# A change to a kernel

A Trainium2 kernel in raw Bass. Each change is traced through the code before it is run; then its result is given, and at the end why.

## The inputs

The reference program's inputs, by name, type and shape:

~~~text
x: float32 [16, 128, 256]
ctx_1024: float32 [16, 128, 256]
L0_attn_rkv_w: float32 [1536, 256]
L0_attn_out_w: float32 [256, 512]
L0_attn_time_decay: float32 [256]
L0_attn_time_first: float32 [256]
L0_attn_time_decay_rev: float32 [256]
L0_attn_time_first_rev: float32 [256]
L0_xattn_Wq: float32 [256, 256]
L0_xattn_bq: float32 [256]
L0_xattn_Wk: float32 [256, 256]
L0_xattn_bk: float32 [256]
L0_xattn_Wv: float32 [256, 256]
L0_xattn_bv: float32 [256]
L0_xattn_Wo: float32 [256, 256]
L0_xattn_bo: float32 [256]
L0_ffn_w_q: float32 [1024, 256]
L0_ffn_w_k: float32 [256, 256]
L0_ffn_w_v: float32 [256, 256]
L0_ffn_w_o: float32 [256, 1024]
L0_ffn_g1: float32 [256]
L0_ffn_g2: float32 [256]
L0_ffn_w_gate: float32 [8, 256]
L0_ffn_w1: float32 [8, 896, 256]
L0_ffn_w3: float32 [8, 896, 256]
L0_ffn_w2: float32 [8, 256, 896]
~~~

## The kernel

This version passes the check below. Parts that the changes do not touch are left out, as marked.

~~~python
from contextlib import ExitStack
import numpy as np
import concourse.bass as bass
from concourse import mybir
F32 = mybir.dt.float32
I32 = mybir.dt.int32
BF16 = mybir.dt.bfloat16
ALU = mybir.AluOpType
ACT = mybir.ActivationFunctionType
AX = mybir.AxisListType
P = 128
B, S, D = 16, 128, 256
TOK = B * S
DC = D // P
# ... lines 15 to 21 left out
E, FFN = 8, 896
# ... lines 23 to 29 stand in the diff
JOB = TILES * P
MAGIC = 12582912.0
# ... lines 32 to 37 left out
class Steps:
    def __init__(self, eng, sem):
        self.eng, self.sem, self.start, self.base, self.at = eng, sem, 0, 0, 0
    def did(self, ins):
        ins.then_inc(self.sem, 1)
        self.at += 1
    def wait(self):
        self.eng.wait_ge(self.sem, self.base + self.at)
    def turn(self, i, per):
        self.base, self.at = self.start + i * per, 0
    def done(self, turns, per):
        assert self.at == per, f"{self.at} steps a turn, not {per}"
        self.start += turns * per
        self.base, self.at = self.start, 0
# ... lines 52 to 57 left out
class Shared:
    def __init__(self, nc, t, out, top):
        self.nc, self.t, self.out, self.top = nc, t, out, top
# ... lines 61 to 70 stand in the diff
        self.normed_d = dram("normed_d", (TOK, D))
        self.expert_d = dram("expert_d", (SORTED, D))
        self.banks = top.enter_context(nc.psum_tensor("banks", [P, 8, 512], F32))
        self.consts = self.buffer(top, "consts", [C_END])
        self.ident = self.consts[:, C_ID:C_ID + P]
        self.magic = self.buffer(top, "magic", [1])
        self.minus_half = self.buffer(top, "minus_half", [4])
        self.logits = self.buffer(top, "logits", [B, E])
        self.ident16 = self.buffer(top, "ident16", [P], BF16)
# ... lines 80 to 86 left out
        self.attend_loads = self.semaphore("attend_loads")
        self.cross_inputs = ExitStack()
        self.cross_w = [self.buffer(self.cross_inputs, n, [DC, D]) for n in ("w_q", "w_k", "w_v", "w_o")]
        self.bqk = self.buffer(self.cross_inputs, "bqk", [2 * DC])
        self.bias_rows = self.buffer(self.cross_inputs, "bias_rows", [2, D])
# ... lines 92 to 97 stand in the diff
        self.x_turned = [self.buffer(self.mix_inputs, f"x_turned{d}", [DC, TOK]) for d in range(2)]
# ... lines 99 to 103 left out
        self.s_fill = self.semaphore("s_fill")
        self.s_held = self.semaphore("s_held")
    def semaphore(self, name):
        return self.top.enter_context(self.nc.semaphore(name))
    def buffer(self, stack, name, shape, dt=F32):
        return stack.enter_context(self.nc.sbuf_tensor(name, [P] + shape, dt))
    def begin(self, sp, stage):
        sp.sem_inc(self.begins[stage], 1)
    def load_mix_inputs(self, sp):
        t = self.t
        for src, dst in ((t["rkv_t"], self.w_rkv), (t["x_fwd_t"], self.x_turned[0]), (t["x_bwd_t"], self.x_turned[1]),
                         (t["out_t"], self.w_out)):
            sp.dma_start(dst[:, :, :], src.rearrange("(c p) n -> p c n", p=P)).then_inc(self.mix_loads, 16)
    def load_cross_weights(self, sp):
        t = self.t
        for n, dst in zip(("wq", "wk", "wv", "wo"), self.cross_w):
            sp.dma_start(dst[:, :, :], t[n].rearrange("(c p) n -> p c n", p=P)).then_inc(self.cross_loads, 16)
# ... lines 121 to 123 left out
    def load_cross_rows(self, sp, j, n):
# ... lines 125 to 150 stand in the diff
    pool_clipped = k.semaphore("pool_clipped")
# ... lines 152 to 246 stand in the diff
            for a in range(DVE_TILES):
                last = dve.tensor_scalar(level[j][:, a, :], level[j][:, a, :], stat[j][:, LOW, a:a + 1],
                                         stat[j][:, HIGH, a:a + 1], ALU.max, ALU.min)
            last.then_inc(clipped, 1)
        dve.tensor_copy(k.ident16[:, :], k.ident).then_inc(k.s_fill, 1)
# ... lines 252 to 258 stand in the diff
            for a in range(TILES):
# ... lines 260 to 282 stand in the diff
                last = pool.tensor_scalar(level[j][:, a, :], level[j][:, a, :], stat[j][:, LOW, a:a + 1],
                                          stat[j][:, HIGH, a:a + 1], ALU.max, ALU.min)
            last.then_inc(pool_clipped, 1)
# ... lines 286 to 302 stand in the diff
                    pe.wait_ge(bank_read, n * BANKS_JOB + b + 1)
# ... lines 304 to 316 stand in the diff
def mix_stage(k):
    nc, t, banks = k.nc, k.t, k.banks
# ... lines 319 to 357 left out
    def in_groups(emit, eng, st=None, per=None):
# ... lines 359 to 371 left out
    def sync(sp):
# ... lines 373 to 375 left out
        def element(g, more):
            if more:
                sp.wait_ge(mix_var, g + 2)
                load_group(g + 1)
            sp.wait_ge(mix_normed, g + 1)
            sp.dma_start(k.mixed_d[bass.ds(g * GT, GT), :].rearrange("(b p) n -> p b n", p=P),
                         k.mixed[:, :, :]).then_inc(mix_stored, 16)
        sp.sem_inc(mix_stored, 16)
# ... lines 384 to 387 left out
        with sp.Fori(0, GROUPS - 1) as g:
            element(g, True)
# ... lines 390 to 395 stand in the diff
    def tensor(pe):
        pe.wait_ge(small_loads, 32)
        pe.wait_ge(k.mix_loads, 16 * 4)
        def project(g, u, n, wait=True):
# ... lines 400 to 417 left out
        def step(u, n, g, is_first, is_last):
            if u < 2 or not is_last:
                project(g + (u + 2) // UNITS, (u + 2) % UNITS, n + 2)
            if u == 1 and not is_first:
                project_out(g - 1)
# ... lines 423 to 426 left out
    def scalar(act):
        st = k.steps["act"]
        def begin(u, n):
# ... lines 430 to 442 left out
        def step(u, n, g, is_first, is_last):
            if u < 2 or not is_last:
                begin((u + 2) % UNITS, n + 2)
# ... lines 446 to 452 left out
    def gpsimd(pool):
        st = k.steps["pool"]
# ... lines 455 to 473 left out
        def scale(g):
            pool.wait_ge(mix_var, g + 2)
            pool.tensor_tensor(ln_scale[:, :], ln_eps[:, :], k.minus_half[:, 0:GB], ALU.pow).then_inc(mix_scale, 1)
        def step(u, n, g, is_first, is_last):
            if u < 3 or not is_last:
                new_parts((u + 1) % UNITS, n + 1)
            add_old(u, n)
            if u == 2 and not is_first:
                scale(g - 1)
# ... lines 483 to 489 left out
    def vector(dve):
        st = k.steps["dve"]
# ... lines 492 to 516 left out
        def finish(u, n):
# ... lines 518 to 525 left out
            to = y[:, u, :, :] if u < DC else y[:, u, :, ::-1]
# ... lines 527 to 550 left out
        def step(u, n, g, is_first, is_last):
            scans(u, n)
            if u < 2 or not is_last:
                gaps((u + 2) % UNITS, n + 2)
            if u == 3 and not is_first:
                norm_rows(g - 1)
            if u == 1 and not is_first:
                dve.wait_ge(mix_out, g)
            if u or not is_first:
                finish((u - 1) % UNITS, n - 1)
            if u == 2 and not is_first:
                norm(g - 1)
# ... lines 563 to 580 left out
def norm_stats(k, dve, st, stats, mean, eps, rows):
    st.did(dve.bn_stats(stats, rows))
    st.wait()
    dve.sem_inc(k.s_held, 1)
# ... lines 585 to 587 left out
def cross_stage(k):
    nc, t, banks = k.nc, k.t, k.banks
# ... lines 590 to 595 stand in the diff
        spread = [k.buffer(own, f"spread{h}", [HALF, S]) for h in range(2)]
# ... lines 597 to 604 left out
        joined = [k.buffer(own, f"joined{j}", [D]) for j in range(2)]
# ... lines 606 to 611 stand in the diff
    qk_read = k.semaphore("qk_read")
# ... lines 613 to 623 left out
    heads_turned = k.semaphore("heads_turned")
    heads_t_ready = k.semaphore("heads_t_ready")
# ... lines 626 to 629 left out
    k.cross_stored = [k.semaphore(f"cross_stored{j}") for j in range(2)]
    LOADS = 7
    TURNS = B // 2
# ... lines 633 to 665 stand in the diff
        pe.sem_inc(scores_ready, 2)
        pe.sem_inc(probs_turned, 4)
        def front(j, n, i, begin=False):
            pe.wait_ge(rows_in[j], 32 * i + 32)
            if not begin:
                pe.wait_ge(heads_t_ready, n)
# ... lines 672 to 692 left out
        def scores(j, h, n, begin=False):
# ... lines 694 to 718 left out
                last.then_inc(heads_summed, 1)
# ... lines 720 to 725 stand in the diff
            last.then_inc(heads_turned, 1)
        def join(j, n, more):
            pe.wait_ge(heads_t_ready, n + 2)
            pe.wait_ge(v_read, n + 1 + more)
# ... lines 730 to 736 stand in the diff
            turn_probs(0, n)
            if prev:
# ... lines 739 to 762 stand in the diff
                               bias=bqk[:, DC + c:DC + c + 1])
            for c in range(DC):
                last = act.activation(q_t[j][:, c, :], banks[:, QK, c * P:(c + 1) * P], ACT.Identity,
                                      bias=bqk[:, c:c + 1])
            last.then_inc(qk_read, 1)
        def soften(h, n):
            act.wait_ge(scores_read, 2 * n + h + 1)
            act.activation(probs[h][:, :, :], probs[h][:, :, :], ACT.Exp, scale=float(XK) ** -0.5).then_inc(exp_ready, 1)
        def collect(h, n):
            for m in range(2):
                act.wait_ge(probs_turned, 4 * n + 2 * h + m + 5)
                act.copy(probs_t[h][:, 4 * m:4 * m + 4, :], banks[:, PROBS_T + m, :].rearrange(
                    "p (a s) -> p a s", a=4)).then_inc(probs_t_ready, 1)
        def back(j, n):
# ... lines 777 to 796 stand in the diff
        head_mask = k.consts[:, C_HEAD:C_HEAD + HALF]
# ... lines 798 to 802 left out
        def add_bias(j, n, i, begin=False):
            pool.wait_ge(rows_in[j], 32 * i + 32)
            if not begin:
                pool.wait_ge(joined_read, n)
            pool.tensor_tensor(x_bias[j][:, :], x_in[j][:, :], bias_rows[:, 1, :], ALU.add).then_inc(bias_added, 1)
# ... lines 808 to 814 stand in the diff
                add_bias(1 - j, n + 1, i + 1, not prev)
                spread_keys(1 - j, 0, n + 1)
                spread_keys(1 - j, 1, n + 1)
        add_bias(0, 0, 0, True)
        for h in range(2):
# ... lines 820 to 825 stand in the diff
            dve.wait_ge(v_ready, n + 1)
            dve.tensor_tensor(v_ones[j][:, :, 0:XK], banks[:, V, 0:D].rearrange("p (h d) -> p h d", h=XH),
                              bias_rows[:, 0, :].rearrange("p (h d) -> p h d", h=XH), ALU.add).then_inc(v_read, 1)
        def peaks(h, n):
# ... lines 830 to 834 left out
            dve.tensor_tensor(probs[h][:, :, :], chunk, wide(peak[h][:, :], S), ALU.subtract).then_inc(scores_read, 1)
# ... lines 836 to 842 left out
        def join(j, n, i):
# ... lines 844 to 848 left out
            dve.wait_ge(cross_scale, n + 1)
# ... lines 850 to 861 stand in the diff
        dve.wait_ge(k.cross_loads, 16 * LOADS)
        dve.sem_inc(joined_read, 1)
# ... lines 864 to 873 stand in the diff
def attend_stage(k):
    nc, t, banks = k.nc, k.t, k.banks
# ... lines 876 to 880 left out
    k.expert_loads = k.semaphore("expert_loads")
# ... lines 882 to 913 left out
    LOADS, TURNS = 6, B // 2
    TURN, Q, KV, PROBS_T, Q_T = 0, 1, 3, 4, 6
    MAX, MIN, SCALE, INV, BASE, LOW, HIGH, TMP = range(8)
    HALF_HD = HD // 2
    def in_steps(emit, eng, st=None, per=None):
        emit(0, 0, -1, False, 2)
        if st:
            st.done(1, st.at)
        with eng.Fori(0, TURNS - 2) as i:
            if st:
                st.turn(i, per)
            for j in (1, 0):
                emit(j, 2 * i + 2 - j, i, True, 2)
        if st:
            st.done(TURNS - 2, per)
        for j, n, more in ((1, B - 3, 2), (0, B - 2, 1), (1, B - 1, 0)):
            emit(j, n, (n - 1) // 2, True, more)
    def sync(sp):
        k.begin(sp, "attend")
        def load(dst, sem, n):
            sp.dma_start(dst[:, :], k.crossed_d[bass.ds(n * S, S), :]).then_inc(sem, 16)
        def load_row(j, n, begin=False):
# ... lines 936 to 938 left out
        def load_expert(j, n, i):
# ... lines 940 to 946 stand in the diff
            for src, dst in ((hidden, k.hidden_d), (normed, k.normed_d)):
                sp.dma_start(dst[bass.ds(n * S, S), :], src[j][:, :]).then_inc(attend_stored[j], 16)
            if res:
                load(row_res[j], res_loaded[j], n + 2)
            if rows:
                load_row(1 - j, n + 5)
        sp.dma_start(k.level_steps[:, :, :], k.steps_d.rearrange("m p a -> p m a")).then_inc(k.expert_loads, 16)
        for j in range(2):
            sp.sem_inc(attend_stored[j], 32)
# ... lines 956 to 976 left out
        def project(n, begin=False):
# ... lines 978 to 1062 left out
    def scalar(act):
        act.wait_ge(k.begins["attend"], 1)
        act.wait_ge(k.attend_loads, 16 * LOADS)
        def take_x(n):
            act.wait_ge(s["xn_turned"], n + 1)
            act.copy(xn_t[:, :, :], banks[:, TURN, 0:D].rearrange("p (c s) -> p c s", c=DC)).then_inc(s["xn_t_ready"], 1)
        def round_kv(j, n):
            act.wait_ge(s["kv_scaled"], n + 1)
            for a in range(2 * KVH):
                last = act.activation(kvq[j][:, a, :], banks[:, KV, a * HD:(a + 1) * HD], ACT.Identity,
                                      bias=k.magic[:, :], scale=kv_stat[:, INV, a:a + 1])
# ... lines 1074 to 1105 left out
        def step(j, n, i, prev, more):
            if more:
                take_x(n + 1)
            soften(n)
            if more:
                round_kv(1 - j, n + 1)
            take_probs(n)
            if more:
                take_q(n + 1)
            take_outputs(n)
            if prev:
                take_hn(n - 1)
            if more:
                take_k(n + 1)
            if prev:
                take_logits(n - 1)
# ... lines 1122 to 1128 left out
    def gpsimd(pool):
# ... lines 1130 to 1134 left out
        def scale(a, name, n):
            pool.wait_ge(s[name + "_var"], n + 1)
            pool.tensor_tensor(rms[a][:, 2:3], rms[a][:, 1:2], k.minus_half[:, 0:1], ALU.pow).then_inc(s[name + "_scale"], 1)
        def step(j, n, i, prev, more):
            pool.wait_ge(s["share_ready"], n + 1)
            pool.tensor_tensor(probs[:, :, :], probs[:, :, :], wide(share[:, :], S), ALU.mult).then_inc(s["probs_ready"], 1)
            if more:
                rotate(n + 1)
            if prev:
                scale(1, "hn", n - 1)
            if more == 2:
                scale(0, "xn", n + 2)
# ... lines 1147 to 1152 left out
        st = k.steps["dve"]
# ... lines 1154 to 1247 left out
        def step(j, n, i, prev, more):
            mask_scores(n)
            if more:
                kv_stats(n + 1)
            shares(n)
            if more:
                rotate_q(n + 1)
                kv_finish(1 - j, n + 1)
            if prev:
                h_stats(1 - j, n - 1, i)
            if more == 2:
                x_stats(j, n + 2, i + 2 - j)
            if prev:
                h_norm(1 - j, n - 1)
            if more == 2:
                x_norm(j, n + 2)
# ... lines 1264 to 1277 left out
    nc, t, banks = k.nc, k.t, k.banks
# ... lines 1279 to 1283 left out
        both = k.buffer(own, "both", [B, E])
# ... lines 1285 to 1290 left out
        before = k.buffer(own, "before", [E, B])
# ... lines 1292 to 1331 left out
        st = k.steps["dve"]
        iota = each(k.consts[:, C_IOTA:C_IOTA + E], B)
        def step(ins):
            st.did(ins)
            st.wait()
# ... lines 1337 to 1348 left out
        step(dve.scalar_tensor_tensor(out=other[:, :, :], in0=chosen[0][:, :, :], scalar=LOWEST, in1=less[:, :, :],
                                      op0=ALU.mult, op1=ALU.add))
# ... lines 1351 to 1369 left out
        step(dve.scalar_tensor_tensor(out=a[:, SHIFT, :], in0=a[:, BEGIN, :], scalar=float(ROWS), in1=before[:, :, 0],
                                      op0=ALU.mult, op1=ALU.subtract))
# ... lines 1372 to 1379 left out
        step(dve.scalar_tensor_tensor(out=lane[:, :, :], in0=block_of[:, :, :], scalar=-float(ROWS), in1=sums[:, :, :],
                                      op0=ALU.mult, op1=ALU.add))
# ... lines 1382 to 1395 left out
def experts_stage(k):
    nc, t, banks = k.nc, k.t, k.banks
# ... lines 1398 to 1424 left out
    UP, TURN, Y = 0, 4, 6
    TURNS = BLOCKS // 2
    assert BLOCKS % 2
    AHEAD = 4
    def in_steps(emit, eng):
        emit(0, 0, 0, False, 2)
        with eng.Fori(0, TURNS - 1) as i:
            for j in (1, 0):
                emit(j, 2 * i + 2 - j, i, True, 2)
        emit(1, BLOCKS - 2, TURNS - 1, True, 1)
        emit(0, BLOCKS - 1, TURNS - 1, True, 0)
# ... lines 1436 to 1441 left out
        def store(j, n):
            sp.wait_ge(y_ready, n + 3)
            sp.dma_start(k.expert_d[bass.ds(n * ROWS, ROWS), :], y[j][:, :]).then_inc(expert_stored[j], 16)
# ... lines 1445 to 1479 left out
        def step(j, n, i, prev, more):
            expert = expert_of(n)
            last_expert = expert_of(n - 1) if prev else None
            pe.wait_ge(parts_ready, n + 1)
            for f in range(FC):
                up_product(j, n, f, expert)
                if prev:
                    down_product(1 - j, n - 1, f, last_expert)
                if more and f == 1:
                    turn(1 - j, n + 1, i + 1 if prev else 0)
# ... lines 1490 to 1498 left out
    def scalar(act):
# ... lines 1500 to 1506 left out
        def first_chunk(j, n, f):
            act.wait_ge(up_summed, FC * n + f + 1)
            at, _ = bank(j, f)
            for m in range(2):
                last = act.activation(chunk[slot(j, f)][:, m, :], banks[:, at, m * D:m * D + ROWS], ACT.Copy,
                                      scale=steps[j][:, m, f * DC:f * DC + 1])
# ... lines 1513 to 1520 left out
        def step(j, n, i, prev, more):
            for f in range(FC):
                first_chunk(j, n, f)
                if f:
                    soften(j, n, f - 1)
                if more and f == 2:
                    take_rows(1 - j, n + 1)
            soften(j, n, FC - 1)
            if prev:
                take_y(1 - j, n - 1, i)
# ... lines 1531 to 1536 left out
    def vector(dve):
        def second_chunk(j, n, f):
# ... lines 1539 to 1541 left out
            at, _ = bank(j, f)
# ... lines 1543 to 1550 left out
        def step(j, n, i, prev, more):
            for f in range(FC):
                second_chunk(j, n, f)
                if f:
                    multiply(j, n, f - 1)
            multiply(j, n, FC - 1)
# ... lines 1557 to 1559 left out
        def gather(j, n, begin=False):
# ... lines 1561 to 1567 left out
        def split(j, n, begin=False):
# ... lines 1569 to 1578 left out
        def step(j, n, i, prev, more):
            if more == 2:
                gather(j, n + 2)
            if more:
                split(1 - j, n + 1, not prev)
# ... lines 1584 to 1590 left out
def finish_stage(k):
    nc, t = k.nc, k.t
    GROUP = 4
    N_GROUPS = B // GROUP
    with ExitStack() as own:
# ... lines 1596 to 1601 left out
        scale = k.buffer(own, "finish_scale", [GROUP])
# ... lines 1603 to 1606 left out
    finish_scale = k.semaphore("finish_scale")
# ... lines 1608 to 1634 left out
    def vector(dve):
        st = k.steps["dve"]
# ... lines 1637 to 1641 left out
        for g in range(N_GROUPS):
            tiles = range(GROUP * g, GROUP * (g + 1))
# ... lines 1644 to 1671 left out
def decoder_layer(nc, t, out):
    with ExitStack() as top:
        k = Shared(nc, t, out, top)
        stages = [stage(k) for stage in STAGES]
        steps = {eng: k.semaphore(f"{eng}_steps") for eng in ("dve", "act", "pool")}
# ... lines 1677 to 1726 left out
def laid_out(x, ctx_1024, L0_attn_rkv_w, L0_attn_out_w, L0_attn_time_decay, L0_attn_time_first,
# ... lines 1728 to 1730 left out
    def columns(*vectors):
        return np.concatenate([v.reshape(-1, P) for v in vectors]).T
    qkv = np.concatenate([L0_ffn_w_q, L0_ffn_w_k, L0_ffn_w_v])
    tiles = [qkv.reshape(-1, P, DC, P).transpose(1, 2, 0, 3).reshape(P, -1, P),
# ... lines 1735 to 1744 stand in the diff
        "x_fwd_t": x.reshape(TOK, D).T,
        "x_bwd_t": x[:, ::-1].reshape(TOK, D).T,
        "ctx_t": ctx_1024.reshape(TOK, D).T,
# ... lines 1748 to 1770 left out
~~~

## The check

Each version is built for the chip and then run in the instruction-level simulator with its race detector on. The run must end, and the outputs must be finite and agree with the reference within bounds. A version can fail by a data race, a semaphore race, a deadlock, NaN or inf, wrong values, a read of memory that it has not written, or a refusal by the build. The simulator fills memory that was never written with NaN and refuses most reads of bytes that still belong to an earlier tile.

## Change 1, to the kernel above

~~~diff
--- before.py
+++ after.py
@@ -23,7 +23,8 @@
 FC = FFN // P
 LEVELS = 15.0
 TILES = 14
-JOBS = 27
+NUMBERS = 3 + E
+WHOLES = 2 * E
 ROWS = P
 BLOCKS = (2 * TOK + E * (ROWS - 1)) // ROWS
 SORTED = BLOCKS * ROWS
@@ -61,10 +62,9 @@
         self.steps = {}
         def dram(name, shape, dt=F32):
             return nc.dram_tensor(name, shape, dt, kind="Internal").ap()
-        self.attend_w_d = dram("attend_w_d", (3, P, JOB))
-        self.levels_d = dram("levels_d", (2 * E, P, JOB), BF16)
-        self.steps_d = dram("steps_d", (2 * E, P, TILES))
-        self.down_d = dram("down_d", (E, P, JOB))
+        self.numbers_d = dram("numbers_d", (NUMBERS, P, JOB))
+        self.levels_d = dram("levels_d", (WHOLES, P, JOB), BF16)
+        self.steps_d = dram("steps_d", (WHOLES, P, TILES))
         self.mixed_d = dram("mixed_d", (TOK, D))
         self.crossed_d = dram("crossed_d", (TOK, D))
         self.hidden_d = dram("hidden_d", (TOK, D))
@@ -92,6 +92,8 @@
         self.x_in = [self.buffer(self.cross_inputs, f"x_in{j}", [D]) for j in range(2)]
         self.ctx_t = [self.buffer(self.cross_inputs, f"ctx_t{j}", [DC, S]) for j in range(2)]
         self.mixed = self.buffer(self.cross_inputs, "mixed", [GB, D])
+        self.whole_raw = [self.buffer(self.cross_inputs, f"whole_raw{j}", [TILES, P]) for j in range(2)]
+        self.whole_in = [self.semaphore(f"whole_in{j}") for j in range(2)]
         self.cross_loads = self.semaphore("cross_loads")
         self.rows_in = [self.semaphore(f"rows_in{j}") for j in range(2)]
         self.mix_inputs = ExitStack()
@@ -125,26 +127,42 @@
         sp.dma_start(self.x_in[j][:, :], self.mixed_d[bass.ds(n * S, S), :]).then_inc(self.rows_in[j], 16)
         sp.dma_start(self.ctx_t[j][:, :, :], self.t["ctx_t"].rearrange("(c p) n -> p c n", p=P)[
             :, :, bass.ds(n * S, S)]).then_inc(self.rows_in[j], 16)
+    def load_whole(self, sp, j, n):
+        sp.dma_start(self.whole_raw[j][:, :, :], self.t["weight_jobs"][bass.ds(NUMBERS + n, 1)].rearrange(
+            "o p (a b) -> (o p) a b", a=TILES)).then_inc(self.whole_in[j], 16)
     def load_attend_weights(self, sp):
         t = self.t
         for m in range(3):
             sp.dma_start(self.attend_w[:, TILES * m:TILES * (m + 1), :],
-                         self.attend_w_d[m].rearrange("p (a b) -> p a b", a=TILES)).then_inc(self.attend_loads, 16)
+                         self.numbers_d[m].rearrange("p (a b) -> p a b", a=TILES)).then_inc(self.attend_loads, 16)
         sp.dma_start(self.gate_w[:, :, :], t["gate_t"].rearrange("(c p) e -> p c e", p=P)).then_inc(self.attend_loads, 16)
         for m in range(2):
             sp.dma_start(self.gains[:, m, :], t["rows"][2 + m:3 + m, :].to_broadcast([P, D])).then_inc(self.attend_loads, 16)
+MAX, MIN, SCALE, INV, BASE, LOW, HIGH, TMP = range(8)
+def group_steps(dve, st, a, groups):
+    def step(ins):
+        st.did(ins)
+        st.wait()
+    dve.tensor_reduce(a[:, MAX, :], groups, AX.X, ALU.max)
+    step(dve.tensor_reduce(a[:, MIN, :], groups, AX.X, ALU.min))
+    step(dve.tensor_tensor(a[:, TMP, :], a[:, MAX, :], a[:, MIN, :], ALU.subtract))
+    step(dve.tensor_scalar(a[:, SCALE, :], a[:, TMP, :], 1e-5, 1.0 / LEVELS, ALU.max, ALU.mult))
+    step(dve.reciprocal(a[:, INV, :], a[:, SCALE, :]))
+    step(dve.scalar_tensor_tensor(out=a[:, TMP, :], in0=a[:, MIN, :], scalar=-1.0, in1=a[:, INV, :],
+                                  op0=ALU.mult, op1=ALU.mult))
+    step(dve.tensor_scalar(a[:, BASE, :], a[:, TMP, :], MAGIC, MAGIC, ALU.add, ALU.subtract))
+    step(dve.tensor_scalar(a[:, TMP, :], a[:, BASE, :], 0.0, LEVELS, ALU.max, ALU.min))
+    step(dve.tensor_scalar(a[:, LOW, :], a[:, TMP, :], -1.0, MAGIC, ALU.mult, ALU.add))
+    return dve.tensor_scalar(a[:, HIGH, :], a[:, LOW, :], LEVELS, None, ALU.add)
 def prep_stage(k):
     nc, t, banks = k.nc, k.t, k.banks
     with ExitStack() as own:
         raw = [k.buffer(own, f"raw{j}", [TILES, P]) for j in range(3)]
         level = [k.buffer(own, f"level{j}", [TILES, P]) for j in range(3)]
         turned = [k.buffer(own, f"turned{j}", [TILES, P]) for j in range(3)]
-        level16 = [k.buffer(own, f"level16_{j}", [TILES, P], BF16) for j in range(2)]
-        turned16 = [k.buffer(own, f"turned16_{j}", [TILES, P], BF16) for j in range(2)]
         stat = [k.buffer(own, f"stat{j}", [8, TILES]) for j in range(3)]
     raw_in = [k.semaphore(f"raw_in{j}") for j in range(3)]
     stored = [k.semaphore(f"stored{j}") for j in range(3)]
-    step_stored = [k.semaphore(f"step_stored{j}") for j in range(2)]
     scale_ready = k.semaphore("scale_ready")
     rounded = k.semaphore("rounded")
     clipped = k.semaphore("clipped")
@@ -152,95 +170,55 @@
     tiles_turned = k.semaphore("tiles_turned")
     bank_read = k.semaphore("bank_read")
     dequantised = k.semaphore("dequantised")
-    TURNS, BANKS_JOB = JOBS // 3, 4
+    TURNS, BANKS_JOB = NUMBERS // 3 - 1, 4
     DVE_TILES = 12
-    MAX, MIN, SCALE, INV, BASE, LOW, HIGH, TMP = range(8)
     def in_pipeline(emit, eng, st=None, per=None):
-        for j in range(3):
-            emit(j, j, 0, 3, False)
-        if st:
-            st.done(1, per)
-        with eng.Fori(0, TURNS - 2) as i:
+        with eng.Fori(0, TURNS) as i:
             if st:
                 st.turn(i, per)
             for j in range(3):
-                emit(j, 3 * i + 3 + j, i + 1, 3, j < 2)
+                emit(j, 3 * i + j, i, 3)
         if st:
-            st.done(TURNS - 2, per)
-        for j in range(3):
-            emit(j, JOBS - 3 + j, TURNS - 1, 2 - j, j < 2)
+            st.done(TURNS, per)
+        for n in range(3 * TURNS, NUMBERS):
+            emit(n % 3, n, n // 3, NUMBERS - 1 - n)
     def sync(sp):
         def load(j, n):
             sp.dma_start(raw[j][:, :, :], t["weight_jobs"][bass.ds(n, 1)].rearrange(
                 "o p (a b) -> (o p) a b", a=TILES)).then_inc(raw_in[j], 16)
-        def store(j, n, i):
+        def store(j, n):
             sp.wait_ge(bank_read, (n + 2) * BANKS_JOB)
-            if isinstance(i, int) and i == 0:
-                src, dst = turned[j], k.attend_w_d[j:j + 1]
-            elif j < 2:
-                src, dst = turned16[j], k.levels_d[bass.ds(2 * i - 2 + j, 1)]
-            else:
-                src, dst = turned[j], k.down_d[bass.ds(i - 1, 1)]
-            sp.dma_start(dst.rearrange("o p (a b) -> (o p) a b", a=TILES), src[:, :, :]).then_inc(stored[j], 16)
-        def element(j, n, i, more=True, begin=False):
-            sp.wait_ge(rounded, n + 1)
-            if more:
+            sp.dma_start(k.numbers_d[bass.ds(n, 1)].rearrange("o p (a b) -> (o p) a b", a=TILES),
+                         turned[j][:, :, :]).then_inc(stored[j], 16)
+        def element(j, n, more=True, begin=False):
+            if more:
+                sp.wait_ge(rounded, n + 1)
                 load(j, n + 3)
-            if j < 2 and not (isinstance(i, int) and i == 0):
-                sp.dma_start(k.steps_d[bass.ds(2 * i - 2 + j, 1)].rearrange("o p a -> (o p) a"),
-                             stat[j][:, SCALE, :]).then_inc(step_stored[j], 16)
             if not begin:
-                store((j + 1) % 3, n - 2, i if j == 2 else i - 1)
+                store((j + 1) % 3, n - 2)
         for j in range(3):
             load(j, j)
             sp.sem_inc(stored[j], 16)
-            if j < 2:
-                sp.sem_inc(step_stored[j], 32)
-        for j in range(3):
-            element(j, j, 0, begin=(j < 2))
-        for j in range(3):
-            element(j, 3 + j, 1)
+        for n in range(2):
+            element(n, n, begin=True)
         k.load_mix_inputs(sp)
         k.load_cross_weights(sp)
-        with sp.Fori(2, TURNS - 1) as i:
-            for j in range(3):
-                element(j, 3 * i + j, i)
+        with sp.Fori(0, TURNS) as i:
+            for d in range(3):
+                element((2 + d) % 3, 3 * i + 2 + d)
+        for n in range(3 * TURNS + 2, NUMBERS):
+            element(n % 3, n, more=False)
+        for n in range(NUMBERS - 2, NUMBERS):
+            store(n % 3, n)
         for j in range(3):
-            element(j, JOBS - 3 + j, TURNS - 1, more=False)
-        for j in (1, 2):
-            store(j, JOBS - 3 + j, TURNS - 1)
-        for j in range(3):
-            sp.wait_ge(stored[j], 16 * (TURNS + 1))
-        for j in range(2):
-            sp.wait_ge(step_stored[j], 16 * (TURNS + 1))
+            sp.wait_ge(stored[j], 16 * (1 + len(range(j, NUMBERS, 3))))
     def vector(dve):
         st = k.steps["dve"]
         def steps_of(j, n, i):
-            a = stat[j]
             dve.wait_ge(raw_in[j], 16 * i + 16)
             dve.wait_ge(dequantised, n + 1)
-            if j < 2:
-                dve.wait_ge(step_stored[j], 16 * i + 16)
-            dve.tensor_reduce(a[:, MAX, :], raw[j][:, :, :], AX.X, ALU.max)
-            st.did(dve.tensor_reduce(a[:, MIN, :], raw[j][:, :, :], AX.X, ALU.min))
-            st.wait()
-            st.did(dve.tensor_tensor(a[:, TMP, :], a[:, MAX, :], a[:, MIN, :], ALU.subtract))
-            st.wait()
-            st.did(dve.tensor_scalar(a[:, SCALE, :], a[:, TMP, :], 1e-5, 1.0 / LEVELS, ALU.max, ALU.mult))
-            st.wait()
-            st.did(dve.reciprocal(a[:, INV, :], a[:, SCALE, :]))
-            st.wait()
-            st.did(dve.scalar_tensor_tensor(out=a[:, TMP, :], in0=a[:, MIN, :], scalar=-1.0,
-                                            in1=a[:, INV, :], op0=ALU.mult, op1=ALU.mult))
-            st.wait()
-            st.did(dve.tensor_scalar(a[:, BASE, :], a[:, TMP, :], MAGIC, MAGIC, ALU.add, ALU.subtract))
-            st.wait()
-            st.did(dve.tensor_scalar(a[:, TMP, :], a[:, BASE, :], 0.0, LEVELS, ALU.max, ALU.min))
-            st.wait()
-            st.did(dve.tensor_scalar(a[:, LOW, :], a[:, TMP, :], -1.0, MAGIC, ALU.mult, ALU.add))
-            st.wait()
-            dve.tensor_scalar(a[:, HIGH, :], a[:, LOW, :], LEVELS, None, ALU.add).then_inc(scale_ready, 1)
-        def element(j, n, i, more, whole):
+            group_steps(dve, st, stat[j], raw[j][:, :, :]).then_inc(scale_ready, 1)
+        def element(j, n, i, more):
             if more:
                 steps_of((j + 1) % 3, n + 1, i + (j + 1) // 3)
             dve.wait_ge(rounded, n + 1)
@@ -252,7 +230,7 @@
         steps_of(0, 0, 0)
         st.done(1, 8)
         in_pipeline(element, dve, st, 24)
-        st.done(1, 16)
+        st.done(1, st.at)
     def scalar(act):
         def round_levels(j, n):
             act.wait_ge(scale_ready, n + 1)
@@ -260,23 +238,22 @@
                 last = act.activation(level[j][:, a, :], raw[j][:, a, :], ACT.Identity, bias=k.magic[:, :],
                                       scale=stat[j][:, INV, a:a + 1])
             last.then_inc(rounded, 1)
-        def take_tiles(j, n, i, whole):
+        def take_tiles(j, n, i):
             act.wait_ge(stored[j], 16 * i + 16)
-            to = turned16[j] if whole else turned[j]
             for b in range(BANKS_JOB):
                 tiles = min(4, TILES - 4 * b)
                 act.wait_ge(tiles_turned, n * BANKS_JOB + b + 1)
-                act.copy(to[:, 4 * b:4 * b + tiles, :],
+                act.copy(turned[j][:, 4 * b:4 * b + tiles, :],
                          banks[:, 4 * (j % 2) + b, 0:tiles * P].rearrange("p (a b) -> p a b", a=tiles)).then_inc(bank_read, 1)
-        def element(j, n, i, more, whole):
+        def element(j, n, i, more):
             if more > 1:
                 round_levels((j + 2) % 3, n + 2)
-            take_tiles(j, n, i, whole)
+            take_tiles(j, n, i)
         round_levels(0, 0)
         round_levels(1, 1)
         in_pipeline(element, act)
     def gpsimd(pool):
-        def element(j, n, i, more, whole):
+        def element(j, n, i, more):
             pool.wait_ge(rounded, n + 1)
             pool.sem_inc(k.s_held, 1)
             for a in range(DVE_TILES, TILES):
@@ -286,17 +263,14 @@
             pool.wait_ge(clipped, n + 1)
             pool.wait_ge(pool_clipped, n + 1)
             pool.sem_inc(k.s_held, 1)
-            if whole:
-                last = pool.tensor_scalar(level16[j][:, :, :], level[j][:, :, :], -MAGIC, None, ALU.add)
-            else:
-                for a in range(TILES):
-                    last = pool.tensor_scalar(level[j][:, a, :], level[j][:, a, :], -MAGIC,
-                                              stat[j][:, SCALE, a:a + 1], ALU.add, ALU.mult)
+            for a in range(TILES):
+                last = pool.tensor_scalar(level[j][:, a, :], level[j][:, a, :], -MAGIC,
+                                          stat[j][:, SCALE, a:a + 1], ALU.add, ALU.mult)
             last.then_inc(dequantised, 1)
         pool.sem_inc(dequantised, 3)
         in_pipeline(element, pool)
     def tensor(pe):
-        def element(j, n, i, more, whole):
+        def element(j, n, i, more):
             pe.wait_ge(dequantised, n + 4)
             for b in range(BANKS_JOB):
                 if j == 0:
@@ -304,13 +278,8 @@
                 if j == 2:
                     pe.wait_ge(bank_read, (n - 1) * BANKS_JOB + b + 1)
                 for a in range(min(4, TILES - 4 * b)):
-                    to = banks[:, 4 * (j % 2) + b, a * P:(a + 1) * P]
-                    if whole:
-                        last = pe.matmul(to, level16[j][:, 4 * b + a, :], k.ident16[:, :], start=True, stop=True)
-                    else:
-                        last = pe.transpose(to, level[j][:, 4 * b + a, :], k.ident)
+                    last = pe.transpose(banks[:, 4 * (j % 2) + b, a * P:(a + 1) * P], level[j][:, 4 * b + a, :], k.ident)
                 last.then_inc(tiles_turned, 1)
-        pe.wait_ge(k.s_fill, 3)
         pe.sem_inc(bank_read, BANKS_JOB)
         in_pipeline(element, pe)
     return sync, tensor, vector, scalar, gpsimd
@@ -390,6 +359,7 @@
         sp.wait_ge(mix_stored, 32)
         for j in range(2):
             k.load_cross_rows(sp, j, j)
+            k.load_whole(sp, j, j)
         element(GROUPS - 1, False)
         k.begin(sp, "cross")
         sp.wait_ge(mix_stored, 16 * GROUPS + 16)
@@ -590,6 +560,10 @@
     (wq, wk, wv, wo), bqk, bias_rows, x_in, ctx_t = k.cross_w, k.bqk, k.bias_rows, k.x_in, k.ctx_t
     rows_in = k.rows_in
     with ExitStack() as own:
+        level = [k.buffer(own, f"whole_level{j}", [TILES, P]) for j in range(2)]
+        whole = [k.buffer(own, f"whole{j}", [TILES, P], BF16) for j in range(2)]
+        whole_t = [k.buffer(own, f"whole_t{j}", [TILES, P], BF16) for j in range(2)]
+        stat = [k.buffer(own, f"whole_stat{j}", [8, TILES]) for j in range(2)]
         x_t = [k.buffer(own, f"x_t{j}", [DC, S]) for j in range(2)]
         q_t = [k.buffer(own, f"q_t{j}", [DC, S]) for j in range(2)]
         k_t = [k.buffer(own, f"k_t{j}", [DC, S]) for j in range(2)]
@@ -606,6 +580,20 @@
         ln = [k.buffer(own, f"cross_ln{j}", [12]) for j in range(2)]
         crossed = [k.buffer(own, f"crossed{j}", [D]) for j in range(2)]
     k.cross_inputs.close()
+    raw, raw_in = k.whole_raw, k.whole_in
+    scale_ready = k.semaphore("whole_scale_ready")
+    rounded = k.semaphore("whole_rounded")
+    clipped = k.semaphore("whole_clipped")
+    pool_clipped = k.semaphore("whole_pool_clipped")
+    whole_ready = k.semaphore("whole_ready")
+    whole_turned = k.semaphore("whole_turned")
+    whole_read = k.semaphore("whole_read")
+    whole_stored = [k.semaphore(f"whole_stored{j}") for j in range(2)]
+    steps_stored = [k.semaphore(f"whole_steps_stored{j}") for j in range(2)]
+    assert WHOLES == B
+    DVE_TILES = 12
+    ROUNDS = 4
+    ROUND_PARTS = (range(0, 6), range(6, 11), range(11, TILES))
     x_turned = k.semaphore("cross_x_turned")
     x_t_ready = k.semaphore("x_t_ready")
     qk_ready = k.semaphore("qk_ready")
@@ -633,33 +621,54 @@
     TURN, QK, V, SCORES, PROBS_T, HEADS = 0, 1, 2, 3, 5, 7
     joined_read = k.semaphore("joined_read")
     def in_steps(emit, eng, st=None, per=None):
-        emit(0, 0, -1, False, True)
+        emit(0, 0, -1, False, 2)
         if st:
             st.done(1, st.at)
-        with eng.Fori(0, TURNS - 1) as i:
+        with eng.Fori(0, TURNS - 2) as i:
             if st:
                 st.turn(i, per)
             for j in (1, 0):
-                emit(j, 2 * i + 2 - j, i, True, True)
+                emit(j, 2 * i + 2 - j, i, True, 2)
         if st:
-            st.done(TURNS - 1, per)
-        emit(1, B - 1, TURNS - 1, True, False)
+            st.done(TURNS - 2, per)
+        for j, n, more in ((1, B - 3, 2), (0, B - 2, 1), (1, B - 1, 0)):
+            emit(j, n, (n - 1) // 2, True, more)
     def sync(sp):
-        for j in range(2):
-            sp.sem_inc(k.cross_stored[j], 16)
         def store(j, n):
             sp.wait_ge(cross_normed, n + 1)
             sp.dma_start(k.crossed_d[bass.ds(n * S, S), :], crossed[j][:, :]).then_inc(k.cross_stored[j], 16)
-        with sp.Fori(0, TURNS - 1) as i:
-            for j in range(2):
-                n = 2 * i + j
+        def store_steps(j, n):
+            sp.wait_ge(scale_ready, n + 1)
+            sp.dma_start(k.steps_d[bass.ds(n, 1)].rearrange("o p a -> (o p) a"), stat[j][:, SCALE, :]).then_inc(
+                steps_stored[j], 16)
+        def store_whole(j, n):
+            sp.wait_ge(whole_read, ROUNDS * n + ROUNDS)
+            sp.dma_start(k.levels_d[bass.ds(n, 1)].rearrange("o p (a b) -> (o p) a b", a=TILES),
+                         whole_t[j][:, :, :]).then_inc(whole_stored[j], 16)
+        def step(j, n, i, prev, more):
+            if more == 2:
+                sp.wait_ge(rounded, n + 1)
+                k.load_whole(sp, j, n + 2)
                 sp.wait_ge(v_ready, n + 1)
                 sp.wait_ge(bias_added, n + 1)
                 k.load_cross_rows(sp, j, n + 2)
-                store(j, n)
+            if more:
+                store_steps(1 - j, n + 1)
+            if prev:
+                store(1 - j, n - 1)
+                store_whole(1 - j, n - 1)
         for j in range(2):
-            store(j, B - 2 + j)
+            sp.sem_inc(k.cross_stored[j], 16)
+            sp.sem_inc(whole_stored[j], 16)
+            sp.sem_inc(steps_stored[j], 16)
+        store_steps(0, 0)
+        in_steps(step, sp)
+        store(1, B - 1)
+        store_whole(1, B - 1)
+        for j in range(2):
             sp.wait_ge(k.cross_stored[j], 16 * TURNS + 16)
+            sp.wait_ge(whole_stored[j], 16 * TURNS + 16)
+            sp.wait_ge(steps_stored[j], 16 * TURNS + 16)
     def tensor(pe):
         pe.wait_ge(k.begins["cross"], 1)
         pe.wait_ge(k.cross_loads, 16 * LOADS)
@@ -720,6 +729,8 @@
         def turn_heads(j, n, more):
             pe.wait_ge(heads_ready, n + 2)
             pe.wait_ge(x_t_ready, n + 1 + more)
+            if not (isinstance(n, int) and n == 0):
+                pe.wait_ge(whole_read, ROUNDS * n)
             for c in range(DC):
                 last = pe.transpose(banks[:, TURN, c * P:(c + 1) * P],
                                     heads[j][:, HALF * c:HALF * (c + 1), :].rearrange("p h d -> p (h d)"), k.ident)
@@ -730,7 +741,21 @@
             for c in range(DC):
                 last = pe.matmul(banks[:, V, 0:D], heads_t[j][:, c, :], wo[:, c, :], start=(c == 0), stop=(c == DC - 1))
             last.then_inc(joined_ready, 1)
+        def turn_whole(j, n, r, more):
+            if r == 0:
+                pe.wait_ge(whole_ready, n + 1)
+                pe.wait_ge(x_t_ready, min(n + 2 + more, B) if isinstance(n, int) else n + 2 + more)
+                pe.wait_ge(heads_t_ready, n + 2)
+            else:
+                pe.wait_ge(whole_read, ROUNDS * n + r)
+            for a in range(4 * r, min(4 * r + 4, TILES)):
+                last = pe.matmul(banks[:, TURN, (a - 4 * r) * P:(a - 4 * r + 1) * P], whole[j][:, a, :], k.ident16[:, :],
+                                 start=True, stop=True)
+            last.then_inc(whole_turned, 1)
         def step(j, n, i, prev, more):
+            def tiles(r):
+                if prev:
+                    turn_whole(1 - j, n - 1, r, min(more, 1))
             scores(j, 1, n)
             if prev:
                 turn_heads(1 - j, n - 1, 1)
@@ -739,24 +764,31 @@
                 join(1 - j, n - 1, 1)
             if more:
                 front(1 - j, n + 1, i + 1)
+            tiles(0)
             sums(j, 0, n)
+            tiles(1)
             turn_probs(1, n)
             if more:
                 scores(1 - j, 0, n + 1)
+            tiles(2)
             sums(j, 1, n)
+            tiles(3)
         front(0, 0, 0, True)
         scores(0, 0, 0, True)
         in_steps(step, pe)
         turn_heads(1, B - 1, 0)
         join(1, B - 1, 0)
+        for r in range(ROUNDS):
+            turn_whole(1, B - 1, r, 0)
     def scalar(act):
         act.wait_ge(k.begins["cross"], 1)
         act.wait_ge(k.cross_loads, 16 * LOADS)
         act.sem_inc(heads_t_ready, 1)
         act.sem_inc(probs_t_ready, 2)
-        def front(j, n):
+        def take_x(j, n):
             act.wait_ge(x_turned, n + 1)
             act.copy(x_t[j][:, :, :], banks[:, TURN, 0:D].rearrange("p (c s) -> p c s", c=DC)).then_inc(x_t_ready, 1)
+        def take_qk(j, n):
             act.wait_ge(qk_ready, n + 1)
             for c in range(DC):
                 act.activation(k_t[j][:, c, :], banks[:, QK, (DC + c) * P:(DC + c + 1) * P], ACT.Identity,
@@ -777,20 +809,55 @@
             act.wait_ge(heads_turned, n + 1)
             act.copy(heads_t[j][:, :, :], banks[:, TURN, 0:D].rearrange("p (c s) -> p c s", c=DC)).then_inc(
                 heads_t_ready, 1)
+        def round_part(j, n, part):
+            if part == 0:
+                act.wait_ge(scale_ready, n + 1)
+                if not (isinstance(n, int) and n < 2):
+                    act.wait_ge(whole_ready, n - 1)
+            for a in ROUND_PARTS[part]:
+                last = act.activation(level[j][:, a, :], raw[j][:, a, :], ACT.Identity, bias=k.magic[:, :],
+                                      scale=stat[j][:, INV, a:a + 1])
+            if part == 2:
+                last.then_inc(rounded, 1)
+        def take_whole(j, n, r, i):
+            if r == 0:
+                act.wait_ge(whole_stored[j], 16 * i + 16)
+            act.wait_ge(whole_turned, ROUNDS * n + r + 1)
+            tiles = range(4 * r, min(4 * r + 4, TILES))
+            act.copy(whole_t[j][:, tiles.start:tiles.stop, :], banks[:, TURN, 0:len(tiles) * P].rearrange(
+                "p (a b) -> p a b", a=len(tiles))).then_inc(whole_read, 1)
         def step(j, n, i, prev, more):
+            def tiles(r):
+                if prev:
+                    take_whole(1 - j, n - 1, r, i)
             if prev:
                 back(1 - j, n - 1)
             collect(0, n)
             soften(1, n)
             if more:
-                front(1 - j, n + 1)
+                take_x(1 - j, n + 1)
+                round_part(1 - j, n + 1, 0)
+                take_qk(1 - j, n + 1)
+            tiles(0)
+            if more:
+                round_part(1 - j, n + 1, 1)
+            tiles(1)
             collect(1, n)
+            tiles(2)
+            if more:
+                round_part(1 - j, n + 1, 2)
+            tiles(3)
             if more:
                 soften(0, n + 1)
-        front(0, 0)
+        take_x(0, 0)
+        take_qk(0, 0)
+        for part in range(3):
+            round_part(0, 0, part)
         soften(0, 0)
         in_steps(step, act)
         back(1, B - 1)
+        for r in range(ROUNDS):
+            take_whole(1, B - 1, r, TURNS - 1)
     def gpsimd(pool):
         pool.wait_ge(k.begins["cross"], 1)
         pool.wait_ge(k.cross_loads, 16 * LOADS)
@@ -808,7 +875,22 @@
         def scale(j, n):
             pool.wait_ge(cross_var, n + 1)
             pool.tensor_tensor(ln[j][:, 9:10], ln[j][:, 8:9], k.minus_half[:, 0:1], ALU.pow).then_inc(cross_scale, 1)
+        def clip_part(j, n):
+            pool.wait_ge(rounded, n + 1)
+            pool.sem_inc(k.s_held, 1)
+            for a in range(DVE_TILES, TILES):
+                last = pool.tensor_scalar(level[j][:, a, :], level[j][:, a, :], stat[j][:, LOW, a:a + 1],
+                                          stat[j][:, HIGH, a:a + 1], ALU.max, ALU.min)
+            last.then_inc(pool_clipped, 1)
+        def make_whole(j, n):
+            pool.wait_ge(clipped, n + 1)
+            pool.wait_ge(pool_clipped, n + 1)
+            pool.sem_inc(k.s_held, 1)
+            pool.tensor_scalar(whole[j][:, :, :], level[j][:, :, :], -MAGIC, None, ALU.add).then_inc(whole_ready, 1)
         def step(j, n, i, prev, more):
+            if prev:
+                make_whole(1 - j, n - 1)
+            clip_part(j, n)
             if prev:
                 scale(1 - j, n - 1)
             if more:
@@ -820,6 +902,7 @@
             spread_keys(0, h, 0)
         in_steps(step, pool)
         scale(1, B - 1)
+        make_whole(1, B - 1)
     def vector(dve):
         st = k.steps["dve"]
         def take_values(j, n):
@@ -850,12 +933,28 @@
             dve.wait_ge(k.cross_stored[j], 16 * i + 16)
             dve.tensor_scalar(crossed[j][:, :], joined[j][:, :], ln[j][:, 6:7], ln[j][:, 9:10],
                               ALU.subtract, ALU.mult).then_inc(cross_normed, 1)
+        def steps_of(j, n, i, begin=False):
+            dve.wait_ge(raw_in[j], 16 * i + 16)
+            dve.wait_ge(steps_stored[j], 16 * i + 16)
+            if not begin:
+                dve.wait_ge(pool_clipped, n - 1)
+            group_steps(dve, st, stat[j], raw[j][:, :, :]).then_inc(scale_ready, 1)
+        def clip(j, n):
+            dve.wait_ge(rounded, n + 1)
+            for a in range(DVE_TILES):
+                last = dve.tensor_scalar(level[j][:, a, :], level[j][:, a, :], stat[j][:, LOW, a:a + 1],
+                                         stat[j][:, HIGH, a:a + 1], ALU.max, ALU.min)
+            last.then_inc(clipped, 1)
         def step(j, n, i, prev, more):
             peaks(1, n)
             if prev:
                 join(1 - j, n - 1, i)
+            clip(j, n)
             if more:
                 take_values(1 - j, n + 1)
+            if more == 2:
+                steps_of(j, n + 2, i + 2 - j)
+            if more:
                 peaks(0, n + 1)
             normalise(j, n)
         dve.wait_ge(k.begins["cross"], 1)
@@ -864,10 +963,12 @@
         dve.sem_inc(heads_ready, 1)
         for j in range(2):
             dve.memset(v_ones[j][:, :, XK:XK + 1], 1.0)
+        steps_of(0, 0, 0, True)
         take_values(0, 0)
         peaks(0, 0)
-        st.done(1, 1)
-        in_steps(step, dve, st, 2 * 5)
+        steps_of(1, 1, 0, True)
+        st.done(1, st.at)
+        in_steps(step, dve, st, 2 * (5 + 8))
         join(1, B - 1, TURNS - 1)
         st.done(1, st.at)
     return sync, tensor, vector, scalar, gpsimd
@@ -940,7 +1041,7 @@
             sp.dma_start(k.levels[:, bass.ds(n, 1), :].rearrange("p o a -> p (o a)"),
                          k.levels_d[bass.ds(n, 1)].rearrange("o p a -> (o p) a")).then_inc(k.expert_loads, 16)
             sp.dma_start(k.down[:, bass.ds(n, 1), :].rearrange("p o a -> p (o a)"),
-                         k.down_d[bass.ds(i, 1), :, j * (JOB // 2):(j + 1) * (JOB // 2)].rearrange("o p a -> (o p) a")).then_inc(k.expert_loads, 16)
+                         k.numbers_d[bass.ds(i + 3, 1), :, j * (JOB // 2):(j + 1) * (JOB // 2)].rearrange("o p a -> (o p) a")).then_inc(k.expert_loads, 16)
         def element(j, n, i, rows=True, res=True):
             load_expert(j, n, i)
             sp.wait_ge(s["hn_ready"], n + 1)
@@ -1735,10 +1836,10 @@
              L0_ffn_w_o.reshape(DC, P, QH, P).transpose(1, 2, 0, 3).reshape(P, -1, P)]
     tiles.append(np.zeros((P, 3 * TILES - sum(a.shape[1] for a in tiles), P), np.float32))
     jobs = [np.concatenate(tiles, axis=1).reshape(P, 3, TILES * P).transpose(1, 0, 2)]
+    jobs.append(L0_ffn_w2.reshape(E, DC, P, FC, P).transpose(0, 2, 3, 1, 4).reshape(E, P, JOB))
     for e in range(E):
         for w in (L0_ffn_w1, L0_ffn_w3):
-            jobs.append(w[e].reshape(FC, P, DC * P).transpose(1, 0, 2).reshape(1, P, TILES * P))
-        jobs.append(L0_ffn_w2[e].reshape(DC, P, FC, P).transpose(1, 2, 0, 3).reshape(1, P, TILES * P))
+            jobs.append(w[e].reshape(FC, P, DC * P).transpose(1, 0, 2).reshape(1, P, JOB))
     arrays = {
         "constants": shape_constants(),
         "x": x.reshape(TOK, D),
~~~

### Trace

1. Hunks in order.
- Constants: `NUMBERS = 11`, `WHOLES = 16`; `JOBS` goes.
- DRAM: `numbers_d` replaces `attend_w_d` and `down_d`.
- Shared: `whole_raw[2]` in `cross_inputs`, and the semaphores `whole_in[2]`; `load_whole`.
- `group_steps` and `MAX..TMP` become module level.
- Prep: `level16`, `turned16`, `step_stored` go; 11 jobs, two loop turns and a five-job tail; the PE wait `s_fill, 3` goes.
- Mix: two `load_whole` calls at its end.
- Cross: new level, whole, whole_t and stat pairs, new semaphores, `in_steps` with `more` 2/1/0, bank TURN shared with the new matmuls.
- Attend: down weights from `numbers_d[i + 3]`.
- Host: job order 3, then 8 of w2, then 16 of w1/w3.

2. Prep indices. `TURNS = 11//3 - 1 = 2`, so the loop covers n=0..5 and the tail 6..10, with `more` 4,3,2,1,0. ACT rounds n+2 while `more > 1`: element 8 rounds job 10. DVE computes n+1 while `more`: element 9 computes job 10. Sync loads 0..2, then 3 and 4, then Fori n=2..7 loads 5..10. Stores are n-2 for n=2..10, giving 0..8, then 9 and 10. Final waits: slots 0 and 1 hold four jobs (80), slot 2 three (64). All counts agree.

3. Prep reuse. Store n waits `bank_read` 4(n+2); the preset 4 plus 4(n+1) equals that. `stored[j]` at 16i+16 admits the i-th write of `turned[j]`. For stat reuse, `dequantised` at n+1 is 3 preset plus jobs through n-3, the last user of the slot. For `level[j]`, ACT rounds n+2 after taking job n-1, so PE has finished that slot. For banks, j=0 waits 4n+b+1 and j=2 waits 4(n-1)+b+1, covering n-1 and n-2; j=1 uses banks last read for n-3, already covered by the preceding j=0 wait. Closed.

4. Could PE now read `k.ident` or `ident16` too early? PE waits `dequantised` n+4, hence Pool, hence `clipped` from DVE, whose queue issued `dve.tensor_copy(k.ident16[:, :], k.ident)` earlier. The skill's PSUM page calls the VectorE queue strict FIFO, and an increment attached to an engine instruction fires on completion; the later clip follows the copy. The cross use waits `whole_ready`, which lies further along the same chain. The original constants load is in omitted lines, but the DVE copy already needs it.

5. Step counts. `group_steps` makes eight `did` calls; HIGH carries `scale_ready`. Prep: 8, then 24 per turn, then 32 in the tail closed by `st.at`. Cross: a turn has two steps of 5+8, which is 26; before and after it `st.at` is used. The asserts hold.

6. Cross indices. Steps are n=0, then 1..12 in six turns, then 13, 14, 15 with i=6, 6, 7. `steps_of(j, n + 2, i + 2 - j)`: n=0 gives index 1; n=1 (i=0, j=1) index 1 for job 3; n=2 (j=0) index 2 for job 4; n=13 index 7 for job 15. `raw_in` at 16·index+16 is exact. `steps_stored` has preset 16 plus one per earlier store, also exact. `take_whole` and `join` use 16i+16: at step 3, job 2 waits 32, the store of job 0; the final one waits 128, preset plus seven stores.

7. Raw and stat reuse. Sync reloads `raw[j]` after `rounded` n+1; ACT has read it, and the DVE reductions precede `scale_ready`. `steps_of(n+2)` comes after `clip(n)`, which waited for ACT's INV reads, and waits `pool_clipped` n+1, covering Pool's LOW/HIGH reads. The SCALE DMA is covered by `steps_stored`. For `level`, `act.wait_ge(whole_ready, n - 1)` with argument n covers make_whole of n-2; arguments 0 and 1 have no predecessor.

8. Is `whole[j]` overwritten while PE reads it? `make_whole` of n-1 waits `clipped` n, which follows `rounded` n. ACT raises that after round 2 of n-3 but before round 3, so `rounded` alone leaves tiles 12 and 13 exposed. However, DVE runs `join(n-2)` before `clip(n-1)`, and Pool's earlier `scale` waits `cross_var` n-1. That statistic comes from PE's join of n-2 in PE step n-1, after `tiles(3)` of step n-2. Matmuls complete in program order per the Trainium skill's TensorE page. The gap closes through `pool.wait_ge(cross_var, n + 1)`.

9. Bank TURN. In PE step n: heads n-1, x of n+1, then whole n-1 rounds 0..3. Heads wait `whole_read` 4(n-1), all previous wholes. Front waits `heads_t_ready` n+1, with no whole between. Round 0 waits `x_t_ready` n+2 and `heads_t_ready` n+1; each later round waits for the previous ACT read. At n=14 the x wait is 16; at n=15 it is `min(16, 16)`; for the last whole `min(17, 16) = 16`. After the loop, heads 15 wait 60, met by wholes 0..14. No two engines share the bank at once. Four 128-column outputs are 512 fp32, one bank, each a self-contained start/stop matmul.

10. Is there a deadlock? ACT step n waits `scale_ready` n+2 from DVE step n-1. That needs raw n+1, loaded first in sync step n-1, after sync step n-2 saw `whole_read` for n-3 from the end of ACT step n-2. ACT step n-2 needs PE step n-2 and Pool's make_whole(n-3), which needs the DVE clip of step n-3. ACT step n's `whole_ready` n is Pool step n's first work, needing the DVE clip of step n-1. DVE step n-1's join needs Pool scale after clip_part(n-1), rounded in ACT step n-2. Every edge goes to an earlier step or earlier in the step. Start: jobs 0 and 1 have their steps computed in the prologue; the first sync wait is `scale_ready` 1. No cycle.

11. `whole_t` is rewritten only after `whole_stored` and stored only at `whole_read` 4n+4. Sync drains all stores before the attend begin, so `levels_d` and `steps_d` are complete before attend reads them and the closed buffers are idle. `numbers_d` is drained in prep.

12. Layout: w2 as `(0, 2, 3, 1, 4)` gives e, then the old (1,2,0,3) order. Down reads index i+3 with the half from j. Wholes 2e and 2e+1 keep the old `levels_d` order; 11+16 is the old 27.

13. Operands. Pool reads fp32 SBUF and writes bf16 SBUF, no PSUM. PE takes bf16 by bf16 into fp32 PSUM. DMA touches no PSUM. In prep the 14,336 bytes of `whole_raw` equal the removed 16-bit buffers. Cross grows by 43,904 bytes; the total cannot be formed because the other persistent allocations are left out.

14. Weighing: no fault stands. The riskiest access is Pool's rewrite of `whole[j]` against PE's round 3; it closes through `cross_var` and PE's join order. Residual risk lies in the unseen space total and omitted lines. The forecast is a pass.

Verdict before the run: it passes the check (chance of passing: 84 in 100).

### Result

The version passed the check.

## Why change 1 passed

A near version failed with a data race:

~~~text
PsumBankConflict: PSUM bank conflict (core 0): Activation READ(banks) and the earlier PE WRITE(banks) both use PSUM bank 0, partitions 0-31, and nothing orders them: the earlier instruction is PE instruction #382 and engine Activation is only synchronized with PE instructions through #380.
Prior Instruction I-1086 :  PE Matmult out=[dt.float32@banks_set+128:[[4096, 128], [1, 128]]] in=[dt.float32@consts_set:[[928, 128], [1, 128]], dt.float32@heads0_set+128:[[256, 128], [1, 128]]] start_tensor_calc=True stop_tensor_calc=True is_transpose=True tile_size=(128, 128) tile_position=(0, 0)  update:S[heads_turned]++1
[cut]
~~~

From that version to this one (the hunks that bear on the fault; 7 others are left out):

~~~diff
--- before.py
+++ after.py
@@ -593,5 +593,5 @@
     assert WHOLES == B
     DVE_TILES = 12
-    ROUNDS = TILES // 2
+    ROUNDS = 4
     ROUND_PARTS = (range(0, 6), range(6, 11), range(11, TILES))
     x_turned = k.semaphore("cross_x_turned")
@@ -730,4 +730,6 @@
             pe.wait_ge(heads_ready, n + 2)
             pe.wait_ge(x_t_ready, n + 1 + more)
+            if not (isinstance(n, int) and n == 0):
+                pe.wait_ge(whole_read, ROUNDS * n)
             for c in range(DC):
                 last = pe.transpose(banks[:, TURN, c * P:(c + 1) * P],
@@ -740,10 +742,13 @@
                 last = pe.matmul(banks[:, V, 0:D], heads_t[j][:, c, :], wo[:, c, :], start=(c == 0), stop=(c == DC - 1))
             last.then_inc(joined_ready, 1)
-        def turn_whole(j, n, r):
+        def turn_whole(j, n, r, more):
             if r == 0:
                 pe.wait_ge(whole_ready, n + 1)
-            pe.wait_ge(whole_read, ROUNDS * n + r + 1)
-            for a in range(2):
-                last = pe.matmul(banks[:, TURN, D + a * P:D + (a + 1) * P], whole[j][:, 2 * r + a, :], k.ident16[:, :],
+                pe.wait_ge(x_t_ready, min(n + 2 + more, B) if isinstance(n, int) else n + 2 + more)
+                pe.wait_ge(heads_t_ready, n + 2)
+            else:
+                pe.wait_ge(whole_read, ROUNDS * n + r)
+            for a in range(4 * r, min(4 * r + 4, TILES)):
+                last = pe.matmul(banks[:, TURN, (a - 4 * r) * P:(a - 4 * r + 1) * P], whole[j][:, a, :], k.ident16[:, :],
                                  start=True, stop=True)
             last.then_inc(whole_turned, 1)
@@ -751,25 +756,22 @@
             def tiles(r):
                 if prev:
-                    turn_whole(1 - j, n - 1, r)
+                    turn_whole(1 - j, n - 1, r, min(more, 1))
             scores(j, 1, n)
-            tiles(0)
             if prev:
                 turn_heads(1 - j, n - 1, 1)
             turn_probs(0, n)
-            tiles(1)
             if prev:
                 join(1 - j, n - 1, 1)
             if more:
                 front(1 - j, n + 1, i + 1)
+            tiles(0)
+            sums(j, 0, n)
+            tiles(1)
+            turn_probs(1, n)
+            if more:
+                scores(1 - j, 0, n + 1)
             tiles(2)
-            sums(j, 0, n)
+            sums(j, 1, n)
             tiles(3)
-            turn_probs(1, n)
-            tiles(4)
-            if more:
-                scores(1 - j, 0, n + 1)
-            tiles(5)
-            sums(j, 1, n)
-            tiles(6)
         front(0, 0, 0, True)
         scores(0, 0, 0, True)
@@ -820,15 +824,14 @@
                 act.wait_ge(whole_stored[j], 16 * i + 16)
             act.wait_ge(whole_turned, ROUNDS * n + r + 1)
-            act.copy(whole_t[j][:, 2 * r:2 * r + 2, :], banks[:, TURN, D:2 * D].rearrange("p (a b) -> p a b", a=2)).then_inc(
-                whole_read, 1)
+            tiles = range(4 * r, min(4 * r + 4, TILES))
+            act.copy(whole_t[j][:, tiles.start:tiles.stop, :], banks[:, TURN, 0:len(tiles) * P].rearrange(
+                "p (a b) -> p a b", a=len(tiles))).then_inc(whole_read, 1)
         def step(j, n, i, prev, more):
             def tiles(r):
                 if prev:
                     take_whole(1 - j, n - 1, r, i)
-            tiles(0)
             if prev:
                 back(1 - j, n - 1)
             collect(0, n)
-            tiles(1)
             soften(1, n)
             if more:
~~~

The fragile place is bank 0 (`TURN`), which now holds head transposes, x transposes and whole tiles. PE writes it and Activation reads it.

In the near version, `tiles(0)` came just before `turn_heads`, and whole tiles used columns `D` to `2 * D` while heads used `0:D`. `turn_heads` waited only for `heads_ready` and `x_t_ready`, so nothing held it behind the Activation copy of the whole tiles. The message names the PE transpose that updates `heads_turned`, #382, with Activation synchronized only through #380. The read is cut; it is likely the `take_whole` copy of round 0.

The deciding rule, from the message and the Trainium skill's PSUM page, is that two engines may not touch one bank and quadrant together, even at disjoint columns.

Now `pe.wait_ge(whole_read, ROUNDS * n)` holds the heads of n until wholes 0..n-1 are copied. Round 0 waits for x and heads through `x_t_ready` and `heads_t_ready`, and later rounds wait for `ROUNDS * n + r`. Heads of n-1, x of n+1 and the four rounds of whole n-1 therefore take turns. The full-width rounds of up to 512 columns need the same waits. A version with only the `turn_heads` wait removed was not run.

On a chip. No chip run of this version is shown, and a pass in the simulator leaves that open.

The trace in hindsight. The forecast was right. Step 9 decided it: its waits were recounted and hold, for example `x_t_ready` 16 at n=14 and n=15, and `whole_read` 60 before heads 15. Step 14 ranked the rewrite of `whole[j]` as riskiest, while the near run broke at bank `TURN`, which step 9 had closed. Step 8 rests partly on the left-out `join` body that raises `cross_var`, step 4 on the left-out constants load, and step 13 left the space total open. The pass settles that space fits and that this schedule ends without a race in the simulator.

To carry over. When new matmuls share a PSUM bank with existing transposes, list every PE write to that bank in issue order and find, for each, the wait that covers the previous Activation read, whatever columns the two use.
